# A change to a kernel

A Trainium2 kernel in raw Bass. Each change is traced through the code before it is run; then its result is given, and at the end why.

## The inputs

From the reference program:

~~~python
kernel_name = 'mk_lm_tower_d1_tok_ids768_r4_bd8a55'
~~~

The reference program's inputs, by name, type and shape:

~~~text
x: int32 [16, 128]
itok_BS_0_15: int32 [16, 128]
itok_BS_0_3: int32 [16, 128]
itok_BS_0_9999: int32 [16, 128]
itok_BS_0_2047: int32 [16, 128]
fside_BS_age_tau: float32 [16, 128]
fside_BS_delays_tau: float32 [16, 128]
L0_tok_word_table: float32 [8000, 192]
L0_tok_modalities_table: float32 [16, 192]
L0_tok_seg_table: float32 [4, 192]
L0_tok_npi_table: float32 [2500, 192]
L0_tok_posi_table: float32 [512, 192]
L0_tok_age_w: float32 [1, 191]
L0_tok_age_b: float32 [191]
L0_tok_age_w0: float32 [1, 1]
L0_tok_age_b0: float32 [1]
L0_tok_delay_w: float32 [1, 191]
L0_tok_delay_b: float32 [191]
L0_tok_delay_w0: float32 [1, 1]
L0_tok_delay_b0: float32 [1]
L0_tok_ln_gamma: float32 [192]
L0_tok_ln_beta: float32 [192]
L0_attn_qkv_w: float32 [576, 192]
L0_attn_qkv_b: float32 [576]
L0_attn_proj_w: float32 [192, 192]
L0_attn_proj_b: float32 [192]
L0_attn_q_norm_w: float32 [16]
L0_attn_k_norm_w: float32 [16]
L0_ffn_ln_w: float32 [192]
L0_ffn_w_router: float32 [192, 16]
L0_ffn_wi: float32 [16, 192, 768]
L0_ffn_wo: float32 [16, 768, 192]
~~~

## The kernel

This version passes the check below. Parts that the changes do not touch are left out, as marked.

~~~python
from contextlib import ExitStack
import concourse.bass as bass
from concourse import mybir
F32 = mybir.dt.float32
BF16 = mybir.dt.bfloat16
I32 = mybir.dt.int32
U32 = mybir.dt.uint32
ALU = mybir.AluOpType
ACT = mybir.ActivationFunctionType
AX = mybir.AxisListType.X
P = 128
NSEQ = 16
D = 192
HALF = D // 2
HEADS = 12
HD = D // HEADS
GROUPS = 3
CHUNKS = HEADS // GROUPS
HPAD = 32
NE = 16
CAP = 64
FF = 768
FC = FF // P
SLOTS = NSEQ * CAP
BT = P
SPLIT = SLOTS // BT
NLISTS = NE * SPLIT
D2 = D - P
WI2 = FF // 2
WI_COLS = FF + WI2
WO_COLS = FC * D
WCOL = WI_COLS + WO_COLS
REST = (slice(D2, P), slice(0, D2))
REST_D = (slice(P, D), slice(0, D2))
GW = GROUPS * HPAD
MODAL_V, SEG_V, WORD_V, NPI_V, POS_V = 16, 4, 8000, 2500, 512
T2V = D - 1
NPAIR = NSEQ // 2
NLATE = NSEQ * P // BT - 1
NTILE = NE + NLATE
NGROW = 6
ROW = 2 * D + 1
BIG = float(1 << 20)
RSQRT_BITS = 1597463007.0
ROUND = 12582912.0
TWO_PI = 6.283185307179586
TWO_PI_BELOW = 6.283185
LN_EPS, NORM_EPS, RMS_EPS = 1e-12, 1e-5, 1e-6
SHARED = 13188
ARENA_FIRST = 9
WCOL_SPARE = 2816
ARENA_SPARE = 384
WCOL_REST = 256
def tower_kernel(nc, t, out):
    assert SPLIT == 8 and NLATE == 15 and NTILE == 31
    ctx = ExitStack()
    with ctx:
        def sb(name, shape, dt=F32):
            return ctx.enter_context(nc.sbuf_tensor(name, shape, dt))
        sems = {}
        def sem(name):
            if name not in sems:
                sems[name] = ctx.enter_context(nc.semaphore("s_" + name))
            return sems[name]
# ... lines 65 to 67 left out
        def carver(ap, start, end):
            at = [start]
            def carve(cols):
                a = at[0]
                at[0] += cols
                assert at[0] <= end, (at[0], end)
                return ap[:, a:a + cols]
            return carve
        arena = carver(weights, ARENA_FIRST * WCOL + ARENA_SPARE, NE * WCOL)
        share_a = carver(shared, 0, SHARED)
# ... lines 78 to 93 left out
        nT = oT
        probsT = [share_a(HEADS * P) for _ in range(2)]
        wqkv = share_a(2 * 3 * D)[0:HALF + 1, :].rearrange("p (k f) -> p k f", k=2)
        wproj = share_a(2 * D)[0:HALF + 1, :].rearrange("p (k f) -> p k f", k=2)
        w_now = [share_b(WCOL) for _ in range(2)]
        grow_low = [share_b(ROW) for _ in range(2)]
        share_b(2 * WCOL - 2 * ROW)
        share_a(4 * WCOL - 4992 - HEADS * HPAD)
        row = [share_a(ROW) for _ in range(2)]
        h1 = [share_a(D) for _ in range(2)]
        x2 = [share_a(D) for _ in range(2)]
        o_sb = [share_a(D) for _ in range(2)]
        hid = share_b(FF)
        hidT = share_b(FC * P)
        res = [share_b(D) for _ in range(2)]
        gT = share_b(2 * P)
        grow = [share_b(ROW) for _ in range(NGROW - 2)] + grow_low
        ident = sb("ident", [P, P])
        identb = sb("identb", [P, 3, P], BF16)
        guard16 = [sb(f"guard16{u}", [P, GW], BF16) for u in range(2)]
        guardT = [sb(f"guardT{u}", [GW, P], BF16) for u in range(2)]
        wrout = sb("wrout", [HALF, 2, NE])
        vectors = sb("vectors", [P, 7, D])
        t2v_w, t2v_b = vectors[:, 0:2, :], vectors[:, 2:4, :]
        gamma_bc, beta_bc, lnw_bc = (vectors[:, k, :] for k in (4, 5, 6))
# ... lines 119 to 130 left out
        pair_small = sb("small", [P, 2, 160])
        small = [pair_small[:, u, :] for u in range(2)]
# ... lines 133 to 138 left out
        logit_all, firsts = (routing(NSEQ * NE) for _ in range(2))
# ... lines 140 to 158 left out
        psum = [ctx.enter_context(nc.psum_tensor(f"psum{u}", [P, 4, 512], F32)) for u in range(2)]
        psum_s = [psum[u][:, 0:3, :] for u in range(2)]
        psum_m = [psum[u][:, 3, :] for u in range(2)]
        def cols(tile, start, n):
            return tile[:, start:start + n]
        def both(start):
            return pair_small[:, :, start]
        STATS, MV, RSTD1, MV2, RSTD2, MV3, RSTD3, SSQ, RSTDN = 0, 8, 10, 12, 14, 16, 18, 20, 22
        NMR1, NMR2, NMR3, STATS3, RSUM, TOP, NEGTOP, EXPS, ZSUM, ONEH, SCR = 24, 25, 26, 28, 72, 84, 92, 93, 109, 110, 126
        TOPF, PRIO, BASE, KEEP, DEST, SPLITNO, RSTD3P = 144, 145, 146, 147, 148, 149, 150
        pair_dram = nc.dram_tensor("pair_rows", [MODAL_V * SEG_V, D], F32).ap()
        rows = nc.dram_tensor("token_rows", [NSEQ * P, ROW], F32).ap()
        lists = nc.dram_tensor("expert_lists", [BT * NLISTS, 1], I32).ap()
        def freed(eng, semaphore, value):
            if not isinstance(value, int) or value > 0:
                eng.wait_ge(semaphore, value)
        def seqs(i):
            return [(u, 2 * i + u) for u in range(2)]
        def odd_start(i):
            return isinstance(i, int) and i in (1, 3)
        def terms_of(i, u):
            return terms_odd[u] if odd_start(i) else terms[u]
        def terms_free(eng, i):
            freed(eng, sem("summed"), (0, 0, 2, 4, 6)[i] if isinstance(i, int) and i < 5 else 2 * i)
        def gathered(i, u):
            if odd_start(i):
                return sem(f"gathered_odd{u}"), 32 * (i + 1)
            return sem(f"gathered{u}"), 32 * (i + 2) if isinstance(i, int) and i < 5 else 64 * (i - 1)
        def live(i):
            return not isinstance(i, int) or 0 <= i < NPAIR
        def phase_a(eng, ahead, turn):
            for i in range(-ahead, 1):
                turn(i)
            with eng.Fori(1, NPAIR - ahead) as i:
                turn(i)
            for i in range(NPAIR - ahead, NPAIR):
                turn(i)
        def tokens_of(q):
            return list_sb[:, q:q + 1] if q < NE else blk_token[:, q - NE:q - NE + 1]
        def count_ps(b, u):
            n0, k = BATCHES[b]
            return psum_s[u][:, 0, 0:k * NE] if b else psum_m[u][:, NE:NE + k * NE]
        EARLY = 3
        FILL_A, FILL_B = 4, 4
        BATCHES = ((0, NSEQ - 4), (NSEQ - 4, 2), (NSEQ - 2, 2))
        assert ARENA_FIRST - EARLY == NPAIR - 2
        N_CONST = 6
        LG = 0
# ... lines 207 to 209 left out
            def load(name, dst, src):
                sp.dma_start(dst, src).then_inc(sem(name), 16)
# ... lines 212 to 226 left out
            def load_expert(e):
                loaded = sem(f"weights{e}")
                for b in range(2):
                    f = slice(b * WI2, (b + 1) * WI2)
                    sp.dma_start(w_by_expert[:, e, f], t["wi"][e][b * D2:b * D2 + P, f]).then_inc(loaded, 16)
                    sp.dma_start(w_by_expert[REST[b], e, FF:WI_COLS],
                                 t["wi"][e][REST_D[b], f]).then_inc(loaded, 16)
                sp.dma_start(w_by_expert[:, e, WI_COLS:WCOL].rearrange("p (k f) -> p k f", k=FC),
                             t["wo"][e].rearrange("(k p) f -> p k f", p=P)).then_inc(loaded, 16)
            def load_expert_at(e):
                at = e * WCOL
                for b in range(2):
                    f = slice(b * WI2, (b + 1) * WI2)
                    sp.dma_start(weights[:, bass.ds(at + b * WI2, WI2)],
                                 t["wi"][bass.ds(e, 1), b * D2:b * D2 + P, f].rearrange("o p f -> p (o f)")).then_inc(sem("weights"), 16)
                    sp.dma_start(weights[REST[b], bass.ds(at + FF, WI2)],
                                 t["wi"][bass.ds(e, 1), REST_D[b], f].rearrange("o p f -> p (o f)")).then_inc(sem("weights"), 16)
                sp.dma_start(weights[:, bass.ds(at + WI_COLS, WO_COLS)].rearrange("p (k f) -> p k f", k=FC),
                             t["wo"][bass.ds(e, 1), :, :].rearrange("o (k p) f -> p (o k) f", p=P)).then_inc(sem("weights"), 16)
            def store_and_load(i, experts):
                for u, n in seqs(i):
                    sp.wait_ge(sem("out0"), n + 1)
                    sp.dma_start(out[bass.ds(n * P, P), :], x2[u]).then_inc(sem("out_plain"), 16)
                    sp.dma_start(rows[bass.ds(n * P, P), :], row[u]).then_inc(sem("out_plain"), 16)
                for e in experts:
                    load_expert_at(e)
# ... lines 253 to 270 left out
            sp.wait_ge(sem("out_plain"), 32 * (NSEQ - 2))
            sp.wait_ge(sem("rows_last"), 32)
            sp.wait_ge(sem("out_last"), 32)
# ... lines 274 to 276 left out
        def _(pool):
# ... lines 278 to 280 left out
            def arrived(name, value):
                if isinstance(value, int):
                    pool.wait_ge(sem(name), value)
                else:
                    pool.wait_ge(sem(name), turn[name])
                    pool.reg_add(turn[name], turn[name], 1)
# ... lines 287 to 307 left out
            G = nc.gpsimd
# ... lines 309 to 323 left out
            def power(i, src, eps, made, done):
                pool.wait_ge(sem(made), 2 * i + 2)
                G.tensor_tensor(both(src[0]), both(src[0]), eps_of[:, eps, :], ALU.add).then_inc(sem(done + "_eps"), 1)
                pool.wait_ge(sem(done + "_eps"), i + 1)
                G.tensor_tensor(both(src[1]), both(src[0]), mhalf[:, :], ALU.pow).then_inc(sem(done), 1)
            def enlist(b, first, past):
                pool.wait_ge(sem("token_all"), 1)
                pool.wait_ge(sem("lists0"), 16)
                pool.wait_ge(sem("dest"), b + 1)
                for n in range(first, past):
                    G.indirect_dma_start(
                        out=lists, out_offset=bass.IndirectOffsetOnAxis(ap=slot_all[:, n:n + 1], axis=0),
                        in_=token_all[:, n:n + 1], in_offset=None, bounds_check=BT * NLISTS - 1, oob_is_err=False,
                    ).then_inc(sem("listed"), 16)
            def turn_pair(i):
                opening, opened = (isinstance(i, int) and i == k for k in (-3, -2))
                if live(i + 2) and not opened:
                    power(i + 2, (MV2 + 1, RSTD2), 1, "mv2", "rstd2")
                if live(i):
                    power(i, (SSQ, RSTDN), 2, "ssq", "rstdn")
                if live(i + 4):
                    gather_tables(i + 4, 0, 0)
                    gather_tables(i + 4, 1, 0)
                if live(i + 3) and not opening and not opened:
                    power(i + 3, (MV + 1, RSTD1), 0, "mv1", "rstd1")
                if live(i + 4):
                    gather_tables(i + 4, 0, 1)
                if opening:
                    power(0, (MV + 1, RSTD1), 0, "mv1", "rstd1")
                    power(0, (MV2 + 1, RSTD2), 1, "mv2", "rstd2")
                if live(i + 4):
                    gather_tables(i + 4, 1, 1)
                if opened:
                    power(1, (MV + 1, RSTD1), 0, "mv1", "rstd1")
                if isinstance(i, int) and i == NPAIR - 2:
                    enlist(0, 0, 8)
                if live(i + 1):
                    power(i + 1, (MV3 + 1, RSTD3), 1, "mv3", "rstd3")
                if isinstance(i, int) and i == NPAIR - 1:
                    enlist(0, 8, NSEQ - 4)
                    enlist(1, NSEQ - 4, NSEQ - 2)
                    enlist(2, NSEQ - 2, NSEQ)
            pool.wait_ge(sem("g"), 6)
            pool.wait_ge(sem("ids"), 2)
            phase_a(pool, 4, turn_pair)
            def gather_rows(q):
                if q >= NE:
                    pool.wait_ge(sem("blk_token"), q - NE + 1)
                G.indirect_dma_start(
                    out=grow[q % NGROW], out_offset=None, in_=rows,
                    in_offset=bass.IndirectOffsetOnAxis(ap=tokens_of(q), axis=0),
                ).then_inc(sem(f"rows{q % NGROW}"), 16)
            def scatter(q):
                pool.wait_ge(sem("res"), q + 1)
                G.indirect_dma_start(
                    out=out, out_offset=bass.IndirectOffsetOnAxis(ap=oidx[q % 2][:, :], axis=0),
                    in_=res[q % 2], in_offset=None, bounds_check=NSEQ * P - 1, oob_is_err=False,
                ).then_inc(sem(f"scattered{q % 2}"), 16)
            pool.wait_ge(sem("out_plain"), 32 * (NSEQ - 2))
            pool.wait_ge(sem("rows_last"), 32)
            pool.wait_ge(sem("lists_read"), 16)
            for q in range(NGROW - 1):
                gather_rows(q)
            pool.wait_ge(sem("out_last"), 32)
            for q in range(NTILE):
                if q + NGROW - 1 < NTILE:
# ... lines 390 to 392 left out
        def _(act):
            S = nc.scalar
            def normalize(dst, src, u, rstd, nmr):
                return S.activation(dst, src, ACT.Identity, scale=cols(small[u], rstd, 1), bias=cols(small[u], nmr, 1))
            def whole_turns(i, u):
                a = terms_of(i, u)[:, 4 * D:6 * D]
                act.wait_ge(sem("arg"), 4 * i + 2 * u + 2)
                freed(act, sem("sin"), 2 * i)
                S.activation(turns[u], a, ACT.Identity, bias=round_up[:, 0:1]).then_inc(sem("turn0"), 1)
            def sines(i, u):
                r = turns[u].rearrange("p (k d) -> p k d", k=2)
                a = terms_of(i, u)[:, 4 * D:6 * D].rearrange("p (k d) -> p k d", k=2)
                act.wait_ge(sem("reduced"), 2 * i + u + 1)
                S.activation(a[:, :, 0:T2V], r[:, :, 0:T2V], ACT.Sin, scale=-TWO_PI_BELOW).then_inc(sem("sin"), 1)
            def attn_in(i):
                for u, n in seqs(i):
                    act.wait_ge(sem("nmr2"), i + 1)
                    freed(act, sem("p_xT"), 2 * i)
                    normalize(xn[u], h_all[:, bass.ds((n + 1) * D - D, D)], u, RSTD2, NMR2).then_inc(sem("xn"), 1)
            def turn_x(i, u):
                act.wait_ge(sem("p_xT"), 2 * i + u + 1)
                S.copy(xT[u][0:HALF, :], psum_s[u][0:HALF, 2, 0:2 * P]).then_inc(sem("xT"), 1)
            def squared(i, u):
                act.wait_ge(sem("p_qkv"), 2 * i + u + 1)
                freed(act, sem("ssqk0"), 2 * i)
                S.activation(squares[u], psum_s[u][:, 0, 0:2 * D], ACT.Square).then_inc(sem("sq"), 1)
            def values(i, u):
                n = 2 * i + u
                act.wait_ge(sem("p_qkv"), n + 1)
                freed(act, sem("p_pv"), n - 1 if not isinstance(i, int) or i else 0)
                S.copy(v_aug[u].rearrange("p (h d) -> p h d", d=HPAD)[:, :, 0:HD],
                       psum_s[u][:, 1, 0:D].rearrange("p (h d) -> p h d", d=HD)).then_inc(sem("v"), 1)
            def copy_pv(i, u):
                act.wait_ge(sem("p_pv"), 2 * i + u + 1)
                S.copy(pvT[u], psum_m[u][:, 0:HEADS * HPAD]).then_inc(sem("pvT"), 1)
            def turn_qk(i, u):
                n = 2 * i + u
                act.wait_ge(sem("p_kT"), n + 1)
                S.copy(kT[u][0:GW, :], psum_s[u][0:GW, 2, :]).then_inc(sem("kT"), 1)
                act.wait_ge(sem("p_qT0"), n + 1)
                S.activation(qT[u][0:GW, :], psum_s[u][0:GW, 1, :], ACT.Copy, scale=qk_scale[0:GW, 0:1]).then_inc(sem("qT"), 1)
            def turn_guard(i, u):
                act.wait_ge(sem("p_guardT"), 2 * i + u + 1)
                S.activation(guardT[u][:, :], psum_m[u][0:GW, 2 * P:3 * P], ACT.Copy, scale=-1.0).then_inc(sem("guardT"), 1)
            def turn_n(i, u):
                act.wait_ge(sem("p_nT"), 2 * i + u + 1)
                S.copy(nT[u][0:HALF, :], psum_m[u][0:HALF, 2 * P:4 * P]).then_inc(sem("nT"), 1)
            def copy_logits(i):
                for u, n in seqs(i):
                    act.wait_ge(sem("p_logit"), n + 1)
                    S.copy(logit_all[:, bass.ds((n + 1) * NE - NE, NE)], psum_m[u][:, LG:LG + NE]).then_inc(sem("logits"), 1)
            def exp_logits(i):
                for u, n in seqs(i):
                    act.wait_ge(sem("negtop"), i + 1)
                    S.activation(cols(small[u], EXPS, NE), logit_all[:, bass.ds((n + 2) * NE - 2 * NE, NE)], ACT.Exp,
                                 bias=cols(small[u], NEGTOP, 1), accum_out=cols(small[u], ZSUM, 1)).then_inc(sem("zsum"), 1)
            def exp_scores(i, u):
                act.wait_ge(sem("p_sT"), 2 * i + u + 1)
                S.activation(probsT[u], psum_s[u].rearrange("p b c -> p (b c)"), ACT.Exp).then_inc(sem("probs"), 1)
            def turn_o(i, u):
                act.wait_ge(sem("p_oT"), 2 * i + u + 1)
                S.copy(oT[u][0:HALF, :], psum_m[u][0:HALF, 2 * P:4 * P]).then_inc(sem("oT"), 1)
            def third_norm(i):
                for u, n in seqs(i):
                    act.wait_ge(sem("rstd3p"), i + 1)
                    freed(act, sem("out_plain"), 64 * i)
                    normalize(x2[u], h1[u], u, RSTD3, NMR3).then_inc(sem("x2"), 1)
            def based(i):
                for u, n in seqs(i):
                    normalize(row[u][:, D:2 * D], h1[u], u, RSTD3P, NMR3).then_inc(sem("base"), 1)
            def row_square(i):
                for u, n in seqs(i):
                    act.wait_ge(sem("x2"), n + 1)
                    S.activation(o_sb[u], x2[u], ACT.Square, scale=D ** -0.5, accum_out=cols(small[u], SSQ, 1)).then_inc(sem("ssq"), 1)
            def turn_pair(i):
                if live(i + 2):
                    turn_x(i + 2, 1)
                opening = isinstance(i, int) and i == -3
                if live(i + 4) and not opening:
                    whole_turns(i + 4, 0)
                if live(i):
                    copy_logits(i)
                if live(i + 4) and not opening:
                    whole_turns(i + 4, 1)
                if live(i + 2):
                    squared(i + 2, 0)
                    squared(i + 2, 1)
                    values(i + 2, 0)
                if live(i):
                    based(i)
                if live(i + 2):
                    values(i + 2, 1)
                if live(i + 1):
                    copy_pv(i + 1, 0)
                    copy_pv(i + 1, 1)
                if live(i):
                    exp_logits(i)
                if live(i + 1):
                    turn_o(i + 1, 0)
                    turn_o(i + 1, 1)
                if live(i + 4) and not opening:
                    sines(i + 4, 0)
                if live(i + 2):
                    if isinstance(i, int) and i == -2:
                        act.wait_ge(sem("qk_scale"), 1)
                    turn_qk(i + 2, 0)
                if live(i + 4) and not opening:
                    sines(i + 4, 1)
                if isinstance(i, int) and i == -4:
                    for u in range(2):
                        whole_turns(1, u)
                    for u in range(2):
                        sines(1, u)
                if live(i + 2):
                    turn_qk(i + 2, 1)
                if live(i + 1):
                    third_norm(i + 1)
                    row_square(i + 1)
                if live(i + 3):
                    attn_in(i + 3)
                if live(i + 2):
                    turn_guard(i + 2, 0)
                    if isinstance(i, int) and i == -2:
                        act.wait_ge(sem("lists0"), 16)
                    exp_scores(i + 2, 0)
                    turn_guard(i + 2, 1)
                if live(i + 1):
                    turn_n(i + 1, 0)
                if live(i + 3):
                    turn_x(i + 3, 0)
                if live(i + 1):
                    turn_n(i + 1, 1)
                if live(i + 2):
                    exp_scores(i + 2, 1)
# ... lines 527 to 530 left out
            def turn_rows(q):
                act.wait_ge(sem("b_gT"), q + 1)
                S.copy(gT, psum[0][:, 2, 0:2 * P]).then_inc(sem("gT"), 1)
            def relu(q):
                act.wait_ge(sem("b_hid"), q + 1)
                S.activation(hid.rearrange("p (b c) -> p b c", b=2), hid_ps, ACT.Relu).then_inc(sem("hid"), 1)
            def turn_hid(q):
                act.wait_ge(sem("b_hidT"), q + 1)
                S.copy(hidT, hidT_ps).then_inc(sem("hidT"), 1)
            for u, n in seqs(NPAIR - 1):
                act.wait_ge(sem("base"), n + 1)
                act.wait_ge(sem("normed"), n + 1)
                act.wait_ge(sem("rp"), n + 1)
                act.dma_start(rows[n * P:(n + 1) * P, :], row[u]).then_inc(sem("rows_last"), 16)
            for u, n in seqs(NPAIR - 1):
                act.wait_ge(sem("out0"), n + 1)
                act.dma_start(out[n * P:(n + 1) * P, :], x2[u]).then_inc(sem("out_last"), 16)
            act.wait_ge(sem("rows_last"), 32)
            act.wait_ge(sem("out_last"), 32)
            turn_rows(0)
            relu(0)
            for q in range(NTILE):
                if q + 1 < NTILE:
# ... lines 554 to 558 left out
        def _(dve):
            V = nc.vector
            for u in range(2):
                for tile in (xT[u], oT[u]):
                    V.memset(tile[HALF:HALF + 1, :], 1.0).then_inc(sem("ones"), 1)
                V.memset(v_aug[u].rearrange("p (h d) -> p h d", d=HPAD)[:, :, HD:HD + 1], 1.0).then_inc(sem("ones"), 1)
                V.memset(v_aug[u].rearrange("p (h d) -> p h d", d=HPAD)[:, :, HD + 1:HPAD], 0.0).then_inc(sem("ones"), 1)
            V.memset(round_up[:, :], ROUND).then_inc(sem("rounds"), 1)
            V.memset(no_token, 0).then_inc(sem("zeroed"), 1)
# ... lines 568 to 574 left out
            for k, rows in tables:
                V.tensor_scalar(wrapped[:, k, :], rawid[:, k, :], 0.0, float(rows), ALU.is_lt, ALU.mult).then_inc(sem("wrap"), 1)
            for k, rows in tables:
                dve.wait_ge(sem("wrap"), k + 1)
# ... lines 579 to 595 left out
            def reduce_args(i):
                a = [terms_of(i, u)[:, 4 * D:6 * D].rearrange("p (k d) -> p k d", k=2) for u in range(2)]
                for u, n in seqs(i):
                    terms_free(dve, i)
                    dve.wait_ge(sem("in_turns"), 1)
                    for k in range(2):
                        V.scalar_tensor_tensor(a[u][:, k, :], t2v_w[:, k, :], tau[:, k, bass.ds(n, 1)], t2v_b[:, k, :],
                                               ALU.mult, ALU.add).then_inc(sem("arg"), 1)
            def reduce_args_on(i):
                a = [terms_of(i, u)[:, 4 * D:6 * D].rearrange("p (k d) -> p k d", k=2) for u in range(2)]
                r = [turns[u].rearrange("p (k d) -> p k d", k=2) for u in range(2)]
                for u, n in seqs(i):
                    x, y = a[u][:, :, 0:T2V], r[u][:, :, 0:T2V]
                    dve.wait_ge(sem("turn0"), n + 1)
                    V.scalar_tensor_tensor(y, y, -ROUND, x, ALU.add, ALU.subtract).then_inc(sem("reduced"), 1)
            def variance(i, src, source, stats_at, mv_at, tag):
                for u, n in seqs(i):
                    dve.wait_ge(sem("ident"), 7)
                    dve.wait_ge(sem(source), n + 1)
                    V.bn_stats(cols(small[u], stats_at, 6), src(u, n)).then_inc(sem("stats" + tag), 1)
                for u, n in seqs(i):
                    dve.wait_ge(sem("ident"), 7)
                    dve.wait_ge(sem("stats" + tag), n + 1)
                    V.bn_aggr(cols(small[u], mv_at, 2), cols(small[u], stats_at, 6)).then_inc(sem("mv" + tag), 1)
            def shift(i, mv_at, rstd_at, nmr_at, tag):
                dve.wait_ge(sem("rstd" + tag), i + 1)
                V.scalar_tensor_tensor(both(nmr_at), both(mv_at), -1.0, both(rstd_at),
                                       ALU.mult, ALU.mult).then_inc(sem("nmr" + tag), 1)
            def plus_one(i):
                V.tensor_scalar(both(RSTD3P), both(RSTD3), 1.0, None, ALU.add).then_inc(sem("rstd3p"), 1)
            def centre(i):
                for u, n in seqs(i):
                    h = h_of(u, n)
                    dve.wait_ge(sem("vectors"), 32)
                    dve.wait_ge(sem("mv1"), n + 1)
                    V.scalar_tensor_tensor(h, h, cols(small[u], MV, 1), gamma_bc, ALU.subtract, ALU.mult).then_inc(sem("centred"), 1)
            def scale_shift(i):
                for u, n in seqs(i):
                    h = h_of(u, n)
                    dve.wait_ge(sem("rstd1"), i + 1)
                    dve.wait_ge(sem("centred"), n + 1)
                    V.scalar_tensor_tensor(h, h, cols(small[u], RSTD1, 1), beta_bc, ALU.mult, ALU.add).then_inc(sem("h"), 1)
            def unrouted(i):
                for u, n in seqs(i):
                    dve.wait_ge(sem("base"), n + 1)
                    dve.wait_ge(sem("rp"), n + 1)
                    V.scalar_tensor_tensor(x2[u], row[u][:, 0:D], row[u][:, 2 * D:2 * D + 1], row[u][:, D:2 * D],
                                           ALU.mult, ALU.add).then_inc(sem("out0"), 1)
            def h_of(u, n):
                return h_all[:, bass.ds(n * D, D)]
            def sum_terms(i):
                parts = [terms_of(i, u) for u in range(2)]
                for u, n in seqs(i):
                    dve.wait_ge(sem("sin"), n + 1)
                    dve.wait_ge(*gathered(i, u))
                    V.tensor_tensor(parts[u][:, 0:3 * D], parts[u][:, 0:3 * D], parts[u][:, 3 * D:6 * D], ALU.add).then_inc(sem("added0"), 1)
                for u, n in seqs(i):
                    dve.wait_ge(sem("added0"), n + 1)
                    V.tensor_tensor(parts[u][:, 0:D], parts[u][:, 0:D], parts[u][:, D:2 * D], ALU.add).then_inc(sem("added1"), 1)
                for u, n in seqs(i):
                    dve.wait_ge(sem("added1"), n + 1)
                    V.tensor_tensor(h_of(u, n), parts[u][:, 0:D], parts[u][:, 2 * D:3 * D], ALU.add).then_inc(sem("summed"), 1)
# ... lines 658 to 667 left out
                def newton(step, ins):
                    ins.then_inc(sem("newton"), 1)
                    dve.wait_ge(sem("newton"), 7 * i + step)
# ... lines 671 to 677 left out
            def head_norm(i):
                dve.wait_ge(sem("newton"), 7 * i + 7)
                for u, n in seqs(i):
                    V.tensor_tensor(qk_pad[u].rearrange("p (h d) -> p h d", d=HPAD)[:, :, 0:HD],
                                    psum_s[u][:, 0, 0:2 * D].rearrange("p (h d) -> p h d", d=HD),
                                    rs_qk[:, u, :].unsqueeze(2).broadcast_to([P, 2 * HEADS, HD]), ALU.mult).then_inc(sem("qk"), 1)
            def guard(i, u):
                dve.wait_ge(sem("p_guard"), 2 * i + u + 1)
                V.tensor_reduce(guard16[u][:, :].rearrange("p (g c) -> p g c", c=HPAD)[:, :, 0:CHUNKS],
                                psum_s[u].rearrange("p g (c m) -> p g c m", m=P), AX,
                                ALU.max).then_inc(sem("guard"), 1)
            def attended(i, u):
                n = 2 * i + u
                pv = psum_m[u][:, 0:HEADS * HPAD].rearrange("p (h d) -> p h d", d=HPAD)
                dve.wait_ge(sem("p_pvback"), n + 1)
                freed(dve, sem("ssq"), 2 * i)
                V.reciprocal(cols(small[u], RSUM, HEADS), pv[:, :, HD]).then_inc(sem("rsum"), 1)
                dve.wait_ge(sem("rsum"), n + 1)
                V.tensor_tensor(o_sb[u].rearrange("p (h d) -> p h d", d=HD), pv[:, :, 0:HD],
                                cols(small[u], RSUM, HEADS).unsqueeze(2).broadcast_to([P, HEADS, HD]),
                                ALU.mult).then_inc(sem("o"), 1)
            def residual(i):
                for u, n in seqs(i):
                    dve.wait_ge(sem("p_y"), n + 1)
                    freed(dve, sem("base"), 2 * i)
                    V.tensor_tensor(h1[u], psum_m[u][:, 0:D], h_of(u, n), ALU.add).then_inc(sem("h1"), 1)
            def experts_in(i):
                for u, n in seqs(i):
                    dve.wait_ge(sem("rstdn"), i + 1)
                    freed(dve, sem("out_plain"), 64 * i)
                    V.scalar_tensor_tensor(row[u][:, 0:D], x2[u], cols(small[u], RSTDN, 1), lnw_bc,
                                           ALU.mult, ALU.mult).then_inc(sem("normed"), 1)
            def greatest(i):
                dve.wait_ge(sem("logits"), 2 * i + 2)
                V.tensor_reduce(top_all[:, bass.ds((i + 1) * 2 - 2, 2)],
                                logit_all[:, bass.ds((i + 1) * 2 * NE - 2 * NE, 2 * NE)].rearrange("p (n e) -> p n e", e=NE),
                                AX, ALU.max).then_inc(sem("top"), 1)
                dve.wait_ge(sem("top"), i + 1)
                V.tensor_scalar(both(NEGTOP), top_all[:, bass.ds((i + 2) * 2 - 4, 2)], -1.0, None, ALU.mult).then_inc(sem("negtop"), 1)
            def probability(i):
                for u, n in seqs(i):
                    dve.wait_ge(sem("zsum"), n + 1)
                    V.reciprocal(row[u][:, 2 * D:2 * D + 1], cols(small[u], ZSUM, 1)).then_inc(sem("rp"), 1)
            route_steps = [0]
            def routed(ins):
                route_steps[0] += 1
                ins.then_inc(sem("route"), 1)
                dve.wait_ge(sem("route"), route_steps[0])
            def choose(b):
# ... lines 727 to 852 left out
            def planned(ins):
                steps[0] += 1
                ins.then_inc(sem("plan"), 1)
                dve.wait_ge(sem("plan"), steps[0])
            dve.wait_ge(sem("total"), len(BATCHES))
            def total_over(v):
                return v.unsqueeze(1).broadcast_to([P, NLATE, NE])
# ... lines 860 to 883 left out
            def take_tokens(j):
                dve.wait_ge(sem("lists_read"), 16)
                col = dve.value_load(blk_list[0:1, j:j + 1], min_val=0, max_val=NLISTS - 1)
                V.tensor_copy(blk_token[:, j:j + 1], list_sb[:, bass.ds(col, 1)]).then_inc(sem("blk_token"), 1)
            def take_weights(q, part):
                lo, hi = ((0, WI_COLS), (WI_COLS, WCOL))[part]
                if q >= NE + 2:
                    dve.wait_ge(sem(("b_hid", "b_y")[part]), q - 1)
                V.tensor_copy(w_now[q % 2][:, lo:hi], weights[:, bass.ds(at + lo, hi - lo)]).then_inc(
                    sem(("wi_now", "wo_now")[part]), 1)
# ... lines 894 to 923 left out
        def _(pe):
            T = nc.tensor
            def halves(dst, src, done):
                T.transpose(dst(0), src[:, 0:HALF], ident[:, :])
                T.transpose(dst(1), src[:, HALF:D], ident[:, :]).then_inc(sem(done), 1)
            def over_d(dst, xt, w, start, width, bias):
                k1 = HALF + 1 if bias else HALF
                T.matmul(dst, xt[0:HALF, 0:P], w[0:HALF, 0, start:start + width], start=True, stop=False)
                return T.matmul(dst, xt[0:k1, P:2 * P], w[0:k1, 1, start:start + width], start=False, stop=True)
            def k_pad(u):
                return qk_pad[u][:, HEADS * HPAD:]
            def turn_x(i, u):
                pe.wait_ge(sem("xn"), 2 * i + u + 1)
                freed(pe, sem("probs"), 2 * i + u - 1)
                halves(lambda k: psum_s[u][0:HALF, 2, k * P:(k + 1) * P], xn[u], "p_xT")
            def qkv(i, u):
                pe.wait_ge(sem("xT"), 2 * i + u + 1)
                over_d(psum_s[u][:, 0, 0:2 * D], xT[u], wqkv, 0, 2 * D, True)
                over_d(psum_s[u][:, 1, 0:D], xT[u], wqkv, 2 * D, D, True).then_inc(sem("p_qkv"), 1)
            def turn_qk(i, u):
                n = 2 * i + u
                pe.wait_ge(sem("qk"), n + 1)
                for c in range(CHUNKS):
                    last = T.transpose(psum_s[u][0:GW, 2, c * P:(c + 1) * P], k_pad(u)[:, c * GW:(c + 1) * GW], ident[:, :])
                last.then_inc(sem("p_kT"), 1)
                pe.wait_ge(sem("v"), n + 1)
                for c in range(CHUNKS):
                    last = T.transpose(psum_s[u][0:GW, 1, c * P:(c + 1) * P], qk_pad[u][:, c * GW:(c + 1) * GW], ident[:, :])
                last.then_inc(sem("p_qT0"), 1)
            def guard_scores(i, u):
                n = 2 * i + u
                pe.wait_ge(sem("kT"), n + 1)
                pe.wait_ge(sem("qT"), n + 1)
                for h in range(HEADS):
                    c, g = divmod(h, GROUPS)
                    rows_ = slice(g * HPAD, (g + 1) * HPAD)
                    last = T.matmul(psum_s[u][:, g, c * P:(c + 1) * P], qT[u][rows_, c * P:(c + 1) * P],
                                    kT[u][rows_, c * P:(c + 1) * P], start=True, stop=True)
                last.then_inc(sem("p_guard"), 1)
            def turn_guard(i, u):
                pe.wait_ge(sem("guard"), 2 * i + u + 1)
                freed(pe, sem("h1"), 2 * i + u - 1 if not isinstance(i, int) or i else 0)
                freed(pe, sem("logits"), 2 * i + u - 3 if not isinstance(i, int) or i > 1 else 0)
                T.matmul(psum_m[u][0:GW, 2 * P:3 * P], guard16[u][:, :], identb[:, 2, :], start=True, stop=True).then_inc(sem("p_guardT"), 1)
            def scores_T(i, u):
                pe.wait_ge(sem("guard"), 2 * i + u + 1)
                for h in range(HEADS):
                    c, g = divmod(h, GROUPS)
                    rows_ = slice(g * HPAD, (g + 1) * HPAD)
                    T.matmul(psum_s[u][:, g, c * P:(c + 1) * P], kT[u][rows_, c * P:(c + 1) * P],
                             qT[u][rows_, c * P:(c + 1) * P], start=c == 0, stop=False)
            def subtract_guard(i, u):
                pe.wait_ge(sem("guardT"), 2 * i + u + 1)
                for h in range(HEADS):
                    c, g = divmod(h, GROUPS)
                    at, rows_ = g * HPAD + c, slice(g * HPAD, g * HPAD + CHUNKS)
                    last = T.matmul(psum_s[u][:, g, c * P:(c + 1) * P], identb[rows_, 2, at:at + 1].broadcast_to([CHUNKS, P]),
                                    guardT[u][rows_, :], start=False, stop=c == CHUNKS - 1)
                last.then_inc(sem("p_sT"), 1)
            def attend(i, u):
                pe.wait_ge(sem("probs"), 2 * i + u + 1)
                freed(pe, sem("logits"), 2 * i + u - 1 if not isinstance(i, int) or i else 0)
                for h in range(HEADS):
                    c, g = divmod(h, P // HPAD)
                    at = (h % GROUPS * CHUNKS + h // GROUPS) * P
                    last = T.matmul(psum_m[u][g * HPAD:(g + 1) * HPAD, c * P:(c + 1) * P], v_aug[u][:, h * HPAD:(h + 1) * HPAD],
                                    probsT[u][:, at:at + P], start=True, stop=True)
                last.then_inc(sem("p_pv"), 1)
            def turn_pv(i, u):
                pe.wait_ge(sem("pvT"), 2 * i + u + 1)
                for c in range(HEADS * HPAD // P):
                    last = T.transpose(psum_m[u][:, c * P:(c + 1) * P], pvT[u][:, c * P:(c + 1) * P], ident[:, :])
                last.then_inc(sem("p_pvback"), 1)
            def turn_o(i, u):
                pe.wait_ge(sem("o"), 2 * i + u + 1)
                halves(lambda k: psum_m[u][0:HALF, (2 + k) * P:(3 + k) * P], o_sb[u], "p_oT")
            def project(i, u):
                pe.wait_ge(sem("oT"), 2 * i + u + 1)
                over_d(psum_m[u][:, 0:D], oT[u], wproj, 0, D, True).then_inc(sem("p_y"), 1)
            def turn_n(i, u):
                pe.wait_ge(sem("normed"), 2 * i + u + 1)
                if isinstance(i, int):
                    pe.wait_ge(sem("guardT"), min(2 * i + u + 3, NSEQ))
                else:
                    pe.wait_ge(sem("guardT"), 2 * i + u + 3)
                halves(lambda k: psum_m[u][0:HALF, (2 + k) * P:(3 + k) * P], row[u], "p_nT")
            def logits(i, u):
                pe.wait_ge(sem("nT"), 2 * i + u + 1)
                over_d(psum_m[u][:, LG:LG + NE], nT[u], wrout, 0, NE, False).then_inc(sem("p_logit"), 1)
            def places(b):
                n0, k = BATCHES[b]
                pe.wait_ge(sem("oneh16"), b + 1)
                if b:
                    pe.wait_ge(sem("probs"), NSEQ)
                    freed(pe, sem("placed"), b)
                else:
                    pe.wait_ge(sem("h1"), n0 + k + 2)
                    pe.wait_ge(sem("logits"), n0 + k)
                chosen = onehot16[:, n0:n0 + k, :].rearrange("p n e -> p (n e)")
                for u in range(2):
                    last = T.matmul(count_ps(b, u), identb[:, u, :], chosen, start=True, stop=True)
                last.then_inc(sem("p_prio"), 1)
            def keep_busy(dst, width, times):
                for _ in range(times):
                    T.matmul(dst, ident[:, :], ident[:, 0:width], start=True, stop=True)
            def turn_pair(i):
                if isinstance(i, int) and i == NPAIR - 2:
                    places(0)
                    pe.wait_ge(sem("placed"), 1)
                if live(i + 1):
                    if live(i):
                        pe.wait_ge(sem("h1"), 2 * i + 1)
                        freed(pe, sem("logits"), 2 * i - 1)
                        keep_busy(psum_m[0][:, D:D + P], P, FILL_A)
# ... lines 1038 to 1056 left out
                if live(i + 1):
                    subtract_guard(i + 1, 1)
                if live(i + 2):
                    qkv(i + 2, 0)
                    if not opening:
                        turn_x(i + 2, 1)
                if live(i):
                    logits(i, 0)
                    logits(i, 1)
                if live(i + 2):
                    qkv(i + 2, 1)
                if opening:
                    keep_busy(psum_m[0][:, D:D + P], P, 14)
                if isinstance(i, int) and i == NPAIR - 1:
                    places(2)
                if live(i + 1):
                    attend(i + 1, 0)
                    attend(i + 1, 1)
                    turn_pv(i + 1, 0)
                    turn_pv(i + 1, 1)
                    turn_o(i + 1, 0)
                    turn_o(i + 1, 1)
                    project(i + 1, 0)
                    project(i + 1, 1)
                if isinstance(i, int) and i == NPAIR - 2:
                    places(1)
                if live(i + 2):
                    if live(i + 1):
                        keep_busy(psum_s[0][:, 2, 0:P], P, FILL_B)
                    turn_qk(i + 2, 0)
                    turn_qk(i + 2, 1)
                    guard_scores(i + 2, 0)
                    guard_scores(i + 2, 1)
            pe.wait_ge(sem("ident"), 7)
            pe.wait_ge(sem("ones"), 8)
            pe.wait_ge(sem("const"), 16 * N_CONST)
            phase_a(pe, 2, turn_pair)
            hid_ps = psum[0][:, 0:2, 0:WI2]
            hidT_ps = psum[1][:, 0:2, :].rearrange("p b c -> p (b c)")[:, 0:FC * P]
            def w_of(q):
                return w_by_expert[:, q, :] if q < NE else w_now[q % 2]
            def turn_rows(q):
                pe.wait_ge(sem(f"rows{q % NGROW}"), 16 * (q // NGROW + 1))
                g, to = grow[q % NGROW], psum[0][:, 2, :]
                T.transpose(to[:, 0:P], g[:, 0:P], ident[:, :])
                T.transpose(to[:, P:2 * P], g[:, D2:D], ident[:, :]).then_inc(sem("b_gT"), 1)
# ... lines 1103 to 1117 left out
            def turn_hid(q):
                pe.wait_ge(sem("hid"), q + 1)
                for c in range(FC):
                    last = T.transpose(hidT_ps[:, c * P:(c + 1) * P], hid[:, c * P:(c + 1) * P], ident[:, :])
                last.then_inc(sem("b_hidT"), 1)
            def output(q):
                pe.wait_ge(sem("hidT"), q + 1)
                if q >= NE:
                    pe.wait_ge(sem("wo_now"), q - NE + 1)
                freed(pe, sem("res"), q - 1)
                w = w_of(q)
                for c in range(FC):
                    last = T.matmul(psum[q % 2][:, 3, 0:D], hidT[:, c * P:(c + 1) * P],
                                    w[:, WI_COLS + c * D:WI_COLS + (c + 1) * D], start=c == 0, stop=c == FC - 1)
                last.then_inc(sem("b_y"), 1)
# ... lines 1133 to 1143 left out
def kernel(**inputs):
# ... lines 1145 to 1173 left out
    t = {k[3:]: nc.dram_tensor(k, v.shape, mybir.dt.from_np(v.dtype), kind="ExternalInput").ap()
         for k, v in arrays.items()}
    out = nc.dram_tensor("tower_out", [NSEQ * P, D], F32, kind="ExternalOutput").ap()
# ... lines 1177 to 1180 left out
~~~

## The check

Each version is built for the chip and then run in the instruction-level simulator with its race detector on. The run must end, and the outputs must be finite and agree with the reference within bounds. A version can fail by a data race, a semaphore race, a deadlock, NaN or inf, wrong values, a read of memory that it has not written, or a refusal by the build. The simulator fills memory that was never written with NaN and refuses most reads of bytes that still belong to an earlier tile.

## Change 1, to the kernel above

~~~diff
--- before.py
+++ after.py
@@ -98,11 +98,16 @@
         w_now = [share_b(WCOL) for _ in range(2)]
         grow_low = [share_b(ROW) for _ in range(2)]
         share_b(2 * WCOL - 2 * ROW)
-        share_a(4 * WCOL - 4992 - HEADS * HPAD)
+        share_a(2)
+        row_last = [share_a(ROW) for _ in range(2)]
+        share_a(4 * WCOL - 5378 - 2 * ROW)
         row = [share_a(ROW) for _ in range(2)]
         h1 = [share_a(D) for _ in range(2)]
         x2 = [share_a(D) for _ in range(2)]
         o_sb = [share_a(D) for _ in range(2)]
+        x2_last = [share_a(D)]
+        share_a(62 + 4 * ROW)
+        x2_last.append(share_a(D))
         hid = share_b(FF)
         hidT = share_b(FC * P)
         res = [share_b(D) for _ in range(2)]
@@ -178,6 +183,12 @@
             return isinstance(i, int) and i in (1, 3)
         def terms_of(i, u):
             return terms_odd[u] if odd_start(i) else terms[u]
+        def final(i):
+            return isinstance(i, int) and i == NPAIR - 1
+        def row_of(i, u):
+            return row_last[u] if final(i) else row[u]
+        def x2_of(i, u):
+            return x2_last[u] if final(i) else x2[u]
         def terms_free(eng, i):
             freed(eng, sem("summed"), (0, 0, 2, 4, 6)[i] if isinstance(i, int) and i < 5 else 2 * i)
         def gathered(i, u):
@@ -195,6 +206,10 @@
                 turn(i)
         def tokens_of(q):
             return list_sb[:, q:q + 1] if q < NE else blk_token[:, q - NE:q - NE + 1]
+        def logit_ps(i, u):
+            if isinstance(i, int) and i == NPAIR - 2:
+                return psum_s[0][:, u, 0:NE]
+            return psum_m[u][:, LG:LG + NE]
         def count_ps(b, u):
             n0, k = BATCHES[b]
             return psum_s[u][:, 0, 0:k * NE] if b else psum_m[u][:, NE:NE + k * NE]
@@ -356,9 +371,11 @@
                 if opened:
                     power(1, (MV + 1, RSTD1), 0, "mv1", "rstd1")
                 if isinstance(i, int) and i == NPAIR - 2:
-                    enlist(0, 0, 8)
+                    enlist(0, 0, 6)
                 if live(i + 1):
                     power(i + 1, (MV3 + 1, RSTD3), 1, "mv3", "rstd3")
+                if isinstance(i, int) and i == NPAIR - 2:
+                    enlist(0, 6, 8)
                 if isinstance(i, int) and i == NPAIR - 1:
                     enlist(0, 8, NSEQ - 4)
                     enlist(1, NSEQ - 4, NSEQ - 2)
@@ -440,7 +457,7 @@
             def copy_logits(i):
                 for u, n in seqs(i):
                     act.wait_ge(sem("p_logit"), n + 1)
-                    S.copy(logit_all[:, bass.ds((n + 1) * NE - NE, NE)], psum_m[u][:, LG:LG + NE]).then_inc(sem("logits"), 1)
+                    S.copy(logit_all[:, bass.ds((n + 1) * NE - NE, NE)], logit_ps(i, u)).then_inc(sem("logits"), 1)
             def exp_logits(i):
                 for u, n in seqs(i):
                     act.wait_ge(sem("negtop"), i + 1)
@@ -455,21 +472,25 @@
             def third_norm(i):
                 for u, n in seqs(i):
                     act.wait_ge(sem("rstd3p"), i + 1)
-                    freed(act, sem("out_plain"), 64 * i)
-                    normalize(x2[u], h1[u], u, RSTD3, NMR3).then_inc(sem("x2"), 1)
+                    if not final(i):
+                        freed(act, sem("out_plain"), 64 * i)
+                    normalize(x2_of(i, u), h1[u], u, RSTD3, NMR3).then_inc(sem("x2"), 1)
             def based(i):
                 for u, n in seqs(i):
-                    normalize(row[u][:, D:2 * D], h1[u], u, RSTD3P, NMR3).then_inc(sem("base"), 1)
+                    normalize(row_of(i, u)[:, D:2 * D], h1[u], u, RSTD3P, NMR3).then_inc(sem("base"), 1)
             def row_square(i):
                 for u, n in seqs(i):
                     act.wait_ge(sem("x2"), n + 1)
-                    S.activation(o_sb[u], x2[u], ACT.Square, scale=D ** -0.5, accum_out=cols(small[u], SSQ, 1)).then_inc(sem("ssq"), 1)
+                    S.activation(o_sb[u], x2_of(i, u), ACT.Square, scale=D ** -0.5, accum_out=cols(small[u], SSQ, 1)).then_inc(sem("ssq"), 1)
             def turn_pair(i):
                 if live(i + 2):
                     turn_x(i + 2, 1)
                 opening = isinstance(i, int) and i == -3
                 if live(i + 4) and not opening:
                     whole_turns(i + 4, 0)
+                ending = isinstance(i, int) and i == NPAIR - 2
+                if ending:
+                    copy_pv(NPAIR - 1, 0)
                 if live(i):
                     copy_logits(i)
                 if live(i + 4) and not opening:
@@ -478,15 +499,18 @@
                     squared(i + 2, 0)
                     squared(i + 2, 1)
                     values(i + 2, 0)
-                if live(i):
+                if live(i) and not ending:
                     based(i)
                 if live(i + 2):
                     values(i + 2, 1)
                 if live(i + 1):
-                    copy_pv(i + 1, 0)
+                    if not ending:
+                        copy_pv(i + 1, 0)
                     copy_pv(i + 1, 1)
                 if live(i):
                     exp_logits(i)
+                if ending:
+                    based(i)
                 if live(i + 1):
                     turn_o(i + 1, 0)
                     turn_o(i + 1, 1)
@@ -541,10 +565,10 @@
                 act.wait_ge(sem("base"), n + 1)
                 act.wait_ge(sem("normed"), n + 1)
                 act.wait_ge(sem("rp"), n + 1)
-                act.dma_start(rows[n * P:(n + 1) * P, :], row[u]).then_inc(sem("rows_last"), 16)
+                act.dma_start(rows[n * P:(n + 1) * P, :], row_last[u]).then_inc(sem("rows_last"), 16)
             for u, n in seqs(NPAIR - 1):
                 act.wait_ge(sem("out0"), n + 1)
-                act.dma_start(out[n * P:(n + 1) * P, :], x2[u]).then_inc(sem("out_last"), 16)
+                act.dma_start(out[n * P:(n + 1) * P, :], x2_last[u]).then_inc(sem("out_last"), 16)
             act.wait_ge(sem("rows_last"), 32)
             act.wait_ge(sem("out_last"), 32)
             turn_rows(0)
@@ -639,7 +663,8 @@
                 for u, n in seqs(i):
                     dve.wait_ge(sem("base"), n + 1)
                     dve.wait_ge(sem("rp"), n + 1)
-                    V.scalar_tensor_tensor(x2[u], row[u][:, 0:D], row[u][:, 2 * D:2 * D + 1], row[u][:, D:2 * D],
+                    own = row_of(i, u)
+                    V.scalar_tensor_tensor(x2_of(i, u), own[:, 0:D], own[:, 2 * D:2 * D + 1], own[:, D:2 * D],
                                            ALU.mult, ALU.add).then_inc(sem("out0"), 1)
             def h_of(u, n):
                 return h_all[:, bass.ds(n * D, D)]
@@ -704,8 +729,9 @@
             def experts_in(i):
                 for u, n in seqs(i):
                     dve.wait_ge(sem("rstdn"), i + 1)
-                    freed(dve, sem("out_plain"), 64 * i)
-                    V.scalar_tensor_tensor(row[u][:, 0:D], x2[u], cols(small[u], RSTDN, 1), lnw_bc,
+                    if not final(i):
+                        freed(dve, sem("out_plain"), 64 * i)
+                    V.scalar_tensor_tensor(row_of(i, u)[:, 0:D], x2_of(i, u), cols(small[u], RSTDN, 1), lnw_bc,
                                            ALU.mult, ALU.mult).then_inc(sem("normed"), 1)
             def greatest(i):
                 dve.wait_ge(sem("logits"), 2 * i + 2)
@@ -717,7 +743,7 @@
             def probability(i):
                 for u, n in seqs(i):
                     dve.wait_ge(sem("zsum"), n + 1)
-                    V.reciprocal(row[u][:, 2 * D:2 * D + 1], cols(small[u], ZSUM, 1)).then_inc(sem("rp"), 1)
+                    V.reciprocal(row_of(i, u)[:, 2 * D:2 * D + 1], cols(small[u], ZSUM, 1)).then_inc(sem("rp"), 1)
             route_steps = [0]
             def routed(ins):
                 route_steps[0] += 1
@@ -982,7 +1008,10 @@
                 last.then_inc(sem("p_sT"), 1)
             def attend(i, u):
                 pe.wait_ge(sem("probs"), 2 * i + u + 1)
-                freed(pe, sem("logits"), 2 * i + u - 1 if not isinstance(i, int) or i else 0)
+                if final(i):
+                    pe.wait_ge(sem("nT"), 2 * i + u - 1)
+                else:
+                    freed(pe, sem("logits"), 2 * i + u - 1 if not isinstance(i, int) or i else 0)
                 for h in range(HEADS):
                     c, g = divmod(h, P // HPAD)
                     at = (h % GROUPS * CHUNKS + h // GROUPS) * P
@@ -1006,10 +1035,10 @@
                     pe.wait_ge(sem("guardT"), min(2 * i + u + 3, NSEQ))
                 else:
                     pe.wait_ge(sem("guardT"), 2 * i + u + 3)
-                halves(lambda k: psum_m[u][0:HALF, (2 + k) * P:(3 + k) * P], row[u], "p_nT")
+                halves(lambda k: psum_m[u][0:HALF, (2 + k) * P:(3 + k) * P], row_of(i, u), "p_nT")
             def logits(i, u):
                 pe.wait_ge(sem("nT"), 2 * i + u + 1)
-                over_d(psum_m[u][:, LG:LG + NE], nT[u], wrout, 0, NE, False).then_inc(sem("p_logit"), 1)
+                over_d(logit_ps(i, u), nT[u], wrout, 0, NE, False).then_inc(sem("p_logit"), 1)
             def places(b):
                 n0, k = BATCHES[b]
                 pe.wait_ge(sem("oneh16"), b + 1)
@@ -1028,7 +1057,6 @@
                     T.matmul(dst, ident[:, :], ident[:, 0:width], start=True, stop=True)
             def turn_pair(i):
                 if isinstance(i, int) and i == NPAIR - 2:
-                    places(0)
                     pe.wait_ge(sem("placed"), 1)
                 if live(i + 1):
                     if live(i):
@@ -1060,6 +1088,9 @@
                     qkv(i + 2, 0)
                     if not opening:
                         turn_x(i + 2, 1)
+                ending = isinstance(i, int) and i == NPAIR - 2
+                if ending:
+                    attend(NPAIR - 1, 0)
                 if live(i):
                     logits(i, 0)
                     logits(i, 1)
@@ -1070,7 +1101,8 @@
                 if isinstance(i, int) and i == NPAIR - 1:
                     places(2)
                 if live(i + 1):
-                    attend(i + 1, 0)
+                    if not ending:
+                        attend(i + 1, 0)
                     attend(i + 1, 1)
                     turn_pv(i + 1, 0)
                     turn_pv(i + 1, 1)
@@ -1083,6 +1115,8 @@
                 if live(i + 2):
                     if live(i + 1):
                         keep_busy(psum_s[0][:, 2, 0:P], P, FILL_B)
+                    if isinstance(i, int) and i == NPAIR - 3:
+                        places(0)
                     turn_qk(i + 2, 0)
                     turn_qk(i + 2, 1)
                     guard_scores(i + 2, 0)
@@ -1090,7 +1124,7 @@
             pe.wait_ge(sem("ident"), 7)
             pe.wait_ge(sem("ones"), 8)
             pe.wait_ge(sem("const"), 16 * N_CONST)
-            phase_a(pe, 2, turn_pair)
+            phase_a(pe, 3, turn_pair)
             hid_ps = psum[0][:, 0:2, 0:WI2]
             hidT_ps = psum[1][:, 0:2, :].rearrange("p b c -> p (b c)")[:, 0:FC * P]
             def w_of(q):
~~~

### Trace

1. The hunks, in order.
 - Layout: `row_last` and `x2_last` are carved from `shared` through `share_a`.
 - `final`, `row_of`, `x2_of` choose those buffers for pair 7.
 - `logit_ps` moves pair 6's logits from bank 3 of each tensor to `psum_s[0]` banks 0 and 1.
 - Pool: `enlist(0, 0, 8)` is split 0..6 and 6..8 around `power(7, mv3)`.
 - ACT: `copy_logits`, `third_norm`, `based`, `row_square` use the selectors. In turn 6 `copy_pv(7,0)` moves ahead of `copy_logits(6)` and `based(6)` moves after `exp_logits(6)`. The tail DMAs read the new buffers.
 - DVE: `unrouted`, `experts_in`, `probability` use the selectors, and pair 7 drops the `out_plain` wait.
 - PE: `attend(7)` waits `nT` instead of `logits`; `turn_n` and `logits` use the selectors. `attend(7,0)` moves before `logits(6)`, `places(0)` moves from the start of turn 6 into turn 5, and `phase_a` gets ahead 3.

2. Layout in columns. WI_COLS = 1152, WO_COLS = 1152, WCOL = 2304, ROW = 385. The old pad was 9216 − 4992 − 384 = 3840; the new pieces are 2 + 770 + (9216 − 5378 − 770 = 3068) = 3840, so `row` does not move. With both carvers based at 0 (the share_b definition is left out, but pads ending at 4*WCOL fit it), `grow_low` is 4608..5378 and `row_last` is 5378..6148. `row` is 9216..9986, `h1` to 10370, `x2` to 10754, `o_sb` to 11138. `x2_last[0]` is 11138..11330, then 62 + 1540 = 1602 columns, and `x2_last[1]` is 12932..13124, below 13188.

3. Which tiles of the later phase share those bytes? `hid` is 9216..9984, `hidT` to 10752, `res` to 11136, `gT` to 11392, the four `grow` to 12932. `x2_last[0]` overlaps only `gT`, and `x2_last[1]` overlaps no printed tile. ACT writes `gT` in `turn_rows(0)` after `act.wait_ge(sem("out_last"), 32)`, when both DMAs have read `x2_last`; the Trainium skill's DMA page says the full increment means the data has landed. `row_last` overlaps neither `w_now` nor `grow_low`, and its DMA is covered by `rows_last`. Lines 119 to 158 could carve more from `shared`; they are left out.

4. Pair 6 still uses `row` and `x2`, while pair 7 no longer waits on its stores. Can the later phase overwrite them early? Pool waits `out_plain` 32*14 = 448 before any `gather_rows`, and `hid` is written only downstream of a gathered row. That closes it.

5. First writes of the new buffers: `x2_last` by `third_norm(7)`, `row_last` columns 0..192 by `experts_in`, 192..384 by `based`, 384 by `probability`. `unrouted` waits `base` and `rp`, and the row DMA waits `base`, `normed`, `rp`. Every column is written first. The selectors need an integer index: PE's Fori now covers 1..4, so 5, 6, 7 are integers. ACT handles turn −4, so it appears to use ahead 4 and reaches pair 7 from integer turns.

6. PE ahead 3 adds turn −3. `live(i)`, `live(i+1)` and `live(i+2)` have arguments −3, −2, −1, all false, so the printed parts issue nothing. The PE `opening` test is left out.

7. `attend(7,0)` writes `psum_m[0]` columns 0..384. Which readers are open in that bank? It waits `probs` 15 and `nT` 13. `nT` 13 is `turn_n(6,0)`, the ACT read of columns 256..512. `residual(6,0)` is covered by `h1` 13, which turn 6 waits for. Pair 5's logit copies are covered by `logits` 12 in `places(0)`, and the count read by `placed` 1. The guard read precedes `probs` 15 on ACT. For u = 1, `nT` 14 follows `normed` 14, which follows `h1` 14. No bank conflict appears.

8. `logits(6,u)` writes `psum_s[0]` bank u. Did `exp_scores(7,0)`, which reads banks 0..2, finish? `attend(7,0)` stands just before on PE and waited for `probs` 15. ACT may copy bank 0 while PE writes bank 1; the Trainium skill's PSUM page says different banks run clean. `places(1)` later rewrites bank 0 after `oneh16` 2, whose batch is sequences 12 and 13 and so needs those logits. Both u values are safe.

9. ACT turn 6 starts with `copy_pv(7,0)`, waiting `p_pv` 15. PE reaches `attend(7,0)` needing from ACT only turn 5 results (`probs` 15 and `nT` 13 among them). `copy_logits(6)` then needs `logits(6)`, which needs `nT` 14, also turn 5. `copy_pv(7,1)` needs `probs` 16, the last item of turn 5. No cycle.

10. Late `based(6)` reads `h1`, RSTD3P and NMR3. Can pair 7 overwrite them? `residual(7)` has `freed(dve, sem("base"), 2 * i)`, that is 14, and pair 7's statistics and `plus_one(7)` follow `h1`. `based(6)` precedes ACT's `turn_o(7)`, so `p_y` for pair 7 does not block it. `exp_logits(6)` needs `negtop` 7, available after `copy_logits(6)`; `unrouted(6)` needs `rp` anyway, so waiting for a later `base` adds no cycle.

11. `oT` is `nT`: `turn_o(7,0)` on ACT overwrites what `logits(6,0)` reads. It waits `p_oT` 15, issued on PE after `logits(6)`; the Trainium skill says matmuls complete in program order. Closed.

12. `places(0)` in turn 5 waits `oneh16` 1, `h1` 14 and `logits` 12. `project(6)` is earlier in turn 5, and `copy_logits(5)` is early in ACT turn 5. Its output at `psum_m[u]` columns 16..208 is after `residual(6)`, and the next PE use of that bank in turn 6 waits `placed` 1. Is there a cycle through `choose(0)`? `turn_qk(7)` and `guard_scores(7)` now follow `places(0)`, so DVE must issue `choose(0)` before `guard(7,0)`. The batch ends at sequence 11, complete after `greatest(5)` in DVE's turn for pair 5, so that order is available. DVE's turn order is left out, so the point stays open.

13. Pool: `enlist(0, 0, 6)`, `power(7, …)`, `enlist(0, 6, 8)` issue the same eight scatters in total, under waits that stay satisfied once met. `listed` totals are unchanged. Delaying two scatters past `mv3` 16 adds no cycle, since `h1` 16 does not need them.

14. The printed lines show no race, no uninitialised read and no cycle. The riskiest new access is `attend(7,0)` with `logits(6)` in `psum_s[0]`, closed by `pe.wait_ge(sem("probs"), 2 * i + u + 1)` and the `nT` wait. The residual risks are a deadlock if DVE places `choose(0)` after `guard(7,0)`, and an unseen tenant of `shared`. The forecast is a pass.

Verdict before the run: it passes the check (chance of passing: 69 in 100).

### Result

The version passed the check. It also gave the right result on a Trainium2 chip.

## Why change 1 passed

A near version failed with a data race:

~~~text
PsumBankConflict: PSUM bank conflict (core 0): PE WRITE(psum0) and the earlier Activation READ(psum0) both use PSUM bank 3, partitions 0-31, and nothing orders them: the earlier instruction is Activation instruction #264 and engine PE is only synchronized with Activation instructions through #263.
Prior Instruction I-1402 : ACT TensorCopy wait:S[s_p_nT]>=13 out=[dt.float32@weights_set+36352:[[36864, 96], [1, 256]]] in=[dt.float32@psum0_set+1792:[[2048, 96], [1, 256]]]  update:S[s_nT]++1
[cut]
~~~

From that version to this one:

~~~diff
--- before.py
+++ after.py
@@ -99,5 +99,7 @@
         grow_low = [share_b(ROW) for _ in range(2)]
         share_b(2 * WCOL - 2 * ROW)
-        share_a(4 * WCOL - 4992 - HEADS * HPAD)
+        share_a(2)
+        row_last = [share_a(ROW) for _ in range(2)]
+        share_a(4 * WCOL - 5378 - 2 * ROW)
         row = [share_a(ROW) for _ in range(2)]
         h1 = [share_a(D) for _ in range(2)]
@@ -105,7 +107,5 @@
         o_sb = [share_a(D) for _ in range(2)]
         x2_last = [share_a(D)]
-        share_a(62)
-        row_last = [share_a(ROW) for _ in range(2)]
-        share_a(2 * ROW)
+        share_a(62 + 4 * ROW)
         x2_last.append(share_a(D))
         hid = share_b(FF)
@@ -1010,5 +1010,5 @@
                 pe.wait_ge(sem("probs"), 2 * i + u + 1)
                 if final(i):
-                    pe.wait_ge(sem("logits"), 2 * i - 2)
+                    pe.wait_ge(sem("nT"), 2 * i + u - 1)
                 else:
                     freed(pe, sem("logits"), 2 * i + u - 1 if not isinstance(i, int) or i else 0)
~~~

The change moves `attend(NPAIR - 1, 0)` in front of `logits(i, 0)` on PE. `attend(7,0)` writes bank 3 of `psum0`, columns 0 to 383. In the same bank, `turn_n(6,0)` on ACT reads columns 256 to 511 of partitions 0 to 95. In the old order, `logits(6,0)` waited for `nT` 13 before any attend of pair 7; moving the attend ahead of it loses that cover.

The new line `pe.wait_ge(sem("nT"), 2 * i + u - 1)` restores it: 13 for u = 0 and 14 for u = 1.

The near version waited for `logits` 12, which covers only pair 5. Its message names the ACT read I-1402, with `s_p_nT` >= 13, update `s_nT` and input at `psum0_set+1792`, which is 3*512 + 256. That is `turn_n(6,0)`. PE was synchronized only through #263, likely `turn_guard(7,1)`, issued just before it and covered by `guardT` 16. The printed part of the message does not name the PE instruction. The only wait that differs between the two versions stands in `attend`, and `psum0` means u = 0, so it is `attend(7,0)`.

The deciding rule comes from the message and the PSUM skill page: two engines must be ordered per bank and 32-partition quadrant, even at different columns. Pair 6's logits go to banks 0 and 1 of `psum0`, free because `attend(7,0)` first waits for `probs` 15.

The trace in hindsight. Step 7 decided it: it asked which bank 3 readers stay open at `attend(7,0)` and closed `turn_n(6,0)` with `nT` 13, the pair the near version's message points to. Step 8 closed the new logits banks.

Step 12 left open whether DVE reaches `choose(0)` before `guard(7,0)`; the run ended, which settles that doubt for this version. The possible unseen tenant of `shared` in step 3 also caused no failure.

Steps 5, 6, 10 and 12 rested partly on left-out lines: the `phase_a` calls of ACT and DVE, the PE `opening` test, and DVE's turn order.

To carry over. When a matmul group is hoisted past another on TensorE, list the waits it used to inherit from the group it passes. For each PSUM bank and quadrant it writes, check that an explicit wait still covers the last reader on every other engine.
